# A change to a kernel

A Trainium2 kernel in Tile for eight cores. Each change is traced through the code before it is run; then its result is given, and at the end why.

## The inputs

From the reference program:

~~~python
kernel_name = 'mk_flamingo_gated_d1_seqx_r8_662c69'
~~~

The reference program's inputs, by name, type and shape, before any split over the cores:

~~~text
x: bfloat16 [16, 128, 256]
ctx_2048: bfloat16 [16, 128, 256]
g_xattn: bfloat16 [1]
g_ffn: bfloat16 [1]
L0_xattn_Wq: bfloat16 [256, 256]
L0_xattn_bq: bfloat16 [256]
L0_xattn_Wkv: bfloat16 [256, 512]
L0_xattn_bkv: bfloat16 [512]
L0_xattn_Wp: bfloat16 [256, 256]
L0_xattn_bp: bfloat16 [256]
L0_ffn_router_w: bfloat16 [32, 256]
L0_ffn_expert_bias: bfloat16 [32]
L0_ffn_gate_w: bfloat16 [32, 128, 256]
L0_ffn_up_w: bfloat16 [32, 128, 256]
L0_ffn_down_w: bfloat16 [32, 256, 128]
L0_ffn_shared_gate_w: bfloat16 [128, 256]
L0_ffn_shared_up_w: bfloat16 [128, 256]
L0_ffn_shared_down_w: bfloat16 [256, 128]
~~~

## The kernel

This version passes the check below.

~~~python
import math
import concourse.bass as bass
from concourse import mybir
from concourse.masks import make_identity
F32 = mybir.dt.float32
F16 = mybir.dt.float16
BF = mybir.dt.bfloat16
AF = mybir.ActivationFunctionType
ALU = mybir.AluOpType
AX = mybir.AxisListType
ALLC = ("core_a", "core_b", "hbm")
MAGIC = 12582912.0
LN255 = math.log(255.0)
LN255_HI = 5.5390625
GROUPS = [list(range(8))]
def input_shard_spec():
    return {
        "x": (ALLC, None, None),
        "ctx_2048": (ALLC, None, None),
        "L0_ffn_gate_w": (ALLC, None, None),
        "L0_ffn_up_w": (ALLC, None, None),
        "L0_ffn_down_w": (ALLC, None, None),
    }
def kernel(tc, ins, outs):
    nc = tc.nc
    V, S, G, T = nc.vector, nc.scalar, nc.gpsimd, nc.tensor
    out = outs[0]
    ins = {k: v[:] for k, v in ins.items()}
    with tc.sbuf_pool(name="cst", bufs=1) as cst, tc.sbuf_pool(name="wk", bufs=1) as wk:
        ms = tc.manual_schedule()
        ms.__enter__()
        pk_cm = tc.sbuf_pool(name="pk", bufs=1)
        pk = pk_cm.__enter__()
        ctx_sb = pk.tile([128, 2, 256], BF, name="ctx_sb")
        x_sb = cst.tile([128, 2, 256], BF, name="x_sb")
        wq = pk.tile([128, 2, 256], BF, name="wq")
        wkv = pk.tile([128, 2, 512], BF, name="wkv")
        wp = cst.tile([128, 4, 256], BF, name="wp")
        brow = cst.tile([1, 1024], BF, name="brow")
        gg = cst.tile([128, 2], BF, name="gg")
        rw = cst.tile([32, 256], BF, name="rw")
        eb = cst.tile([1, 32], BF, name="eb")
        wge = pk.tile([128, 5, 256], BF, name="wge")
        wue = pk.tile([128, 5, 256], BF, name="wue")
        wde = pk.tile([128, 5, 2, 128], BF, name="wde")
        nc.sync.dma_start(out=ctx_sb[:], in_=ins["ctx_2048"].rearrange("t p c -> p t c"))
        nc.scalar.dma_start(out=wkv[:], in_=ins["L0_xattn_Wkv"].rearrange("(k p) n -> p k n", p=128))
        nc.sync.dma_start(out=brow[0:1, 0:512], in_=ins["L0_xattn_bkv"][None, :])
        nc.scalar.dma_start(out=x_sb[:], in_=ins["x"].rearrange("t p c -> p t c"))
        nc.sync.dma_start(out=wq[:], in_=ins["L0_xattn_Wq"].rearrange("(k p) n -> p k n", p=128))
        nc.scalar.dma_start(out=wge[:, 0:4, :], in_=ins["L0_ffn_gate_w"].rearrange("e i d -> i e d"))
        nc.sync.dma_start(out=brow[0:1, 512:768], in_=ins["L0_xattn_bq"][None, :])
        nc.scalar.dma_start(out=wue[:, 0:4, :], in_=ins["L0_ffn_up_w"].rearrange("e i d -> i e d"))
        for e in range(4):
            nc.sync.dma_start(out=wde[:, e, :, :], in_=ins["L0_ffn_down_w"][e].rearrange("(b p) i -> p b i", p=128))
        nc.sync.dma_start(out=wge[:, 4, :], in_=ins["L0_ffn_shared_gate_w"])
        nc.sync.dma_start(out=wue[:, 4, :], in_=ins["L0_ffn_shared_up_w"])
        nc.sync.dma_start(out=wde[:, 4, :, :], in_=ins["L0_ffn_shared_down_w"].rearrange("(b p) i -> p b i", p=128))
        nc.sync.dma_start(out=rw[:], in_=ins["L0_ffn_router_w"])
        nc.sync.dma_start(out=eb[:], in_=ins["L0_ffn_expert_bias"][None, :])
        nc.sync.dma_start(out=gg[:, 0:1], in_=ins["g_xattn"][None, :].to_broadcast([128, 1]))
        nc.sync.dma_start(out=gg[:, 1:2], in_=ins["g_ffn"][None, :].to_broadcast([128, 1]))
        nc.sync.dma_start(out=brow[0:1, 768:1024], in_=ins["L0_xattn_bp"][None, :])
        idb = cst.tile([128, 128], BF, name="idb")
        idh = cst.tile([128, 128], F16, name="idh")
        make_identity(nc, idb[:])
        ones_b = cst.tile([128, 128], BF, name="ones_b")
        V.memset(ones_b[:], 1.0)
        ones_r = cst.tile([1, 256], BF, name="ones_r")
        V.memset(ones_r[:], 1.0)
        ones_f = cst.tile([128, 32], F32, name="ones_f")
        V.memset(ones_f[:], 1.0)
        neg1024 = cst.tile([128, 1], F16, name="neg1024")
        V.memset(neg1024[:], -1024.0)
        eps5 = cst.tile([128, 1], F32, name="eps5")
        V.memset(eps5[:], 1e-5)
        kstA = pk.tile([128, 2, 16, 32], F16, name="kstA")
        kstB = pk.tile([128, 2, 16, 32], F16, name="kstB")
        qst1 = pk.tile([128, 2, 16, 32], F16, name="qst1")
        qstA = pk.tile([128, 2, 16, 32], F16, name="qstA")
        qstB = cst.tile([128, 2, 16, 32], F16, name="qstB")
        wvp = pk.tile([128, 2, 16, 32], BF, name="wvp")
        bvp = pk.tile([1, 16, 32], BF, name="bvp")
        V.memset(kstB[:], 0.0)
        V.memset(kstB[:, :, :, 16:20], 1.0)
        G.memset(bvp[:], 0.0)
        G.memset(wvp[:], 0.0)
        V.memset(wp[:], 0.0)
        for j in range(4):
            nc.sync.dma_start(
                out=wp[32 * j : 32 * j + 16, :, :],
                in_=ins["L0_xattn_Wp"].rearrange("(g j d) n -> j d g n", g=4, j=4)[j],
            )
        ctxT = pk.tile([128, 2, 256], BF, name="ctxT")
        xT = pk.tile([128, 2, 256], BF, name="xT")
        vT = pk.tile([128, 4, 256], F32, name="vT")
        vd = pk.tile([128, 4, 256], F16, name="vd")
        vmine = cst.tile([128, 512], F16, name="vmine")
        vall = cst.tile([128, 8 * 512 + 16], F16, name="vall")
        vm1 = cst.tile([128, 4], F32, name="vm1")
        vm8 = cst.tile([128, 8, 4], F32, name="vm8")
        kmine = [cst.tile([128, 512], F16, name=f"kmine{g}") for g in range(4)]
        k0 = [cst.tile([128, 8, 256], F16, name=f"k0_{i}") for i in range(2)]
        kall = [None] + [cst.tile([128, 8, 512], F16, name=f"kall{g}") for g in range(1, 4)]
        def kpart(g, part):
            return k0[part][:] if g == 0 else kall[g][:, :, part * 256 : part * 256 + 256]
        qT1 = cst.tile([128, 4, 256], F16, name="qT1")
        qTA = cst.tile([128, 4, 256], F16, name="qTA")
        wmine = cst.tile([128, 4 * 768], BF, name="wmine")
        wsh = cst.tile([128, 768], BF, name="wsh")
        wall = cst.tile([128, 8, 4 * 768], BF, name="wall")
        rwT = cst.tile([128, 2, 32], BF, name="rwT")
        wsum = pk.tile([128, 512], F32, name="wsum")
        atH = cst.tile([128, 4, 256], F16, name="atH")
        atL = cst.tile([128, 4, 256], F16, name="atL")
        lsv = cst.tile([128, 4], F32, name="lsv")
        scq = cst.tile([128, 32], F32, name="scq")
        V.memset(vall[:, 4096:4112], 0.0)
        stats = wk.tile([128, 2, 6], F32, name="stats")
        mv = wk.tile([128, 2, 2], F32, name="mv")
        lnv = wk.tile([128, 2], F32, name="lnv")
        rstd = wk.tile([128, 2], F32, name="rstd")
        nmean = wk.tile([128, 2], F32, name="nmean")
        nmr = wk.tile([128, 2], F32, name="nmr")
        cvl = wk.tile([128, 4], F32, name="cvl")
        cv8 = wk.tile([128, 8, 4], F32, name="cv8")
        nmagic = wk.tile([128, 1], F32, name="nmagic")
        tg = cst.tile([128, 2], F32, name="tg")
        vmx = wk.tile([128, 4], F32, name="vmx")
        vrs = wk.tile([128, 4], F32, name="vrs")
        magic = wk.tile([128, 1], F32, name="magic")
        y_sb = [cst.tile([128, 256], BF, name=f"y_sb{t}") for t in range(2)]
        y_all = [cst.tile([128, 8, 256], BF, name=f"y_all{t}") for t in range(2)]
        x2 = [cst.tile([128, 256], F32, name=f"x2_{t}") for t in range(2)]
        hT = [cst.tile([128, 2, 128], F16, name=f"hT{t}") for t in range(2)]
        ebb = cst.tile([128, 32], F32, name="ebb")
        mhalf = cst.tile([128, 1], F32, name="mhalf")
        pbc = [cst.tile([128, 32, 128], F16, name=f"pbc{t}") for t in range(2)]
        pdr = [tc.dram_tile([32, 128], F16, name=f"pdr{t}") for t in range(2)]
        coll = tc.collective(
            replica_groups=GROUPS,
            shared_outs=[vm8[:], cv8[:], vall[:, 0:4096], wall[:]] + [k_[:] for k_ in k0 + kall[1:]] + [y_[:] for y_ in y_all],
            sems=11,
        )
        cc = coll.__enter__()
        def th(t):
            return t.rearrange("p t h d -> p (t h) d")
        def bc16(sc):
            return sc.unsqueeze(2).to_broadcast([128, 32, 16])
        pa_cm = tc.psum_pool(name="pa", bufs=1)
        pa = pa_cm.__enter__()
        def bank(shape, dtype):
            return pa.tile(shape, dtype, name="st", bufs=4)
        def s1_bank(shape, dtype):
            return pa.tile(shape, dtype, name="s1", bufs=3)
        G.tensor_copy(wvp[:, :, :, 0:16], wkv[:, :, 256:512].rearrange("p k (h d) -> p k h d", d=16))
        G.tensor_copy(bvp[0:1, :, 0:16], brow[0:1, 256:512].rearrange("p (h d) -> p h d", d=16))
        S.preload_act_table_set("natural_log_exp_and_others")
        pt = bank([128, 2, 256], BF)
        for k in range(2):
            for t in range(2):
                T.transpose(pt[:, k, t * 128 : t * 128 + 128], ctx_sb[:, t, k * 128 : k * 128 + 128], idb[:])
        V.tensor_copy(ctxT[:], pt[:])
        psk = bank([128, 2, 256], F32)
        for t in range(2):
            for k in range(2):
                T.matmul(psk[:, t, :], ctxT[:, k, t * 128 : t * 128 + 128], wkv[:, k, 0:256], start=(k == 0), stop=False)
            T.matmul(psk[:, t, :], ones_r[0:1, 0:128], brow[0:1, 0:256], start=False, stop=True)
        V.tensor_copy(idh[:], idb[:])
        for t in range(2):
            V.bn_stats(stats[:, t, :], x_sb[:, t, :])
            V.bn_aggr(mv[:, t, :], stats[:, t, :])
        V.tensor_scalar(nmean[:], mv[:, :, 0], -1.0, None, op0=ALU.mult)
        S.activation(lnv[:], mv[:, :, 1], AF.Ln, bias=eps5[:], scale=1.0)
        S.activation(rstd[:], lnv[:], AF.Exp, scale=-0.5)
        ptx = bank([128, 2, 256], BF)
        for k in range(2):
            for t in range(2):
                T.transpose(ptx[:, k, t * 128 : t * 128 + 128], x_sb[:, t, k * 128 : k * 128 + 128], idb[:])
        S.copy(xT[:], ptx[:])
        psw = bank([128, 512], F32)
        for k in range(2):
            T.matmul(psw[:, 0:256], ones_b[:], wq[:, k, :], start=(k == 0), stop=(k == 1))
        T.matmul(psw[:, 256:512], ones_r[0:1, 0:128], brow[0:1, 512:768], start=True, stop=True)
        S.copy(wsum[:], psw[:])
        qc = pk.tile([128, 2, 256], F32, name="qc")
        G.tensor_tensor(nmr[:], nmean[:], rstd[:], op=ALU.mult)
        for t in range(2):
            G.tensor_scalar(qc[:, t, :], wsum[:, 0:256], nmr[:, t : t + 1], 0.0, op0=ALU.mult, op1=ALU.add)
            G.tensor_tensor(qc[:, t, :], qc[:, t, :], wsum[:, 256:512], op=ALU.add)
        psq = bank([128, 2, 256], F32)
        for t in range(2):
            for k in range(2):
                T.matmul(psq[:, t, :], xT[:, k, t * 128 : t * 128 + 128], wq[:, k, :], start=(k == 0), stop=(k == 1))
        psv = [bank([128, 2, 256], F32) for _ in range(2)]
        for g in range(4):
            wv = [wvp[:, k, 4 * g : 4 * g + 4, :].rearrange("p h d -> p (h d)") for k in range(2)]
            for k in range(2):
                T.matmul(psv[g // 2][:, g % 2, :], wv[k], ctxT[:, k, :], start=(k == 0), stop=False)
            T.matmul(
                psv[g // 2][:, g % 2, :],
                bvp[0:1, 4 * g : 4 * g + 4, :].rearrange("p h d -> p (h d)"),
                ones_r[0:1, :],
                start=False,
                stop=True,
            )
        def w_prep(e, mk):
            pw = mk([128, 768], BF)
            for b in range(2):
                T.transpose(pw[:, b * 128 : b * 128 + 128], wge[:, e, b * 128 : b * 128 + 128], idb[:])
                T.transpose(pw[:, 256 + b * 128 : 384 + b * 128], wue[:, e, b * 128 : b * 128 + 128], idb[:])
                T.transpose(pw[:, 512 + b * 128 : 640 + b * 128], wde[:, e, b, :], idb[:])
            dst = wmine[:, e * 768 : e * 768 + 768] if e < 4 else wsh[:]
            S.copy(dst, pw[:])
        def quant_rows(src, tag):
            am = pk.tile([128, 32], F32, name="am" + tag)
            sc = pk.tile([128, 32], F32, name="sc" + tag)
            rs = pk.tile([128, 32], F32, name="rs" + tag)
            t1 = pk.tile([128, 32, 16], F32, name="t1" + tag)
            s3 = src.rearrange("p t (h d) -> p (t h) d", d=16)
            V.tensor_reduce(am[:], s3, op=ALU.max, axis=AX.X, apply_absolute_value=True)
            V.tensor_scalar(sc[:], am[:], 1.0 / 127.0, 1e-8, op0=ALU.mult, op1=ALU.max)
            V.reciprocal(rs[:], sc[:])
            V.tensor_tensor(t1[:], s3, bc16(rs[:]), op=ALU.mult)
            V.tensor_scalar(t1[:], t1[:], MAGIC, MAGIC, op0=ALU.add, op1=ALU.subtract)
            return t1, sc
        t1k, sck = quant_rows(psk[:], "k")
        kd = pk.tile([128, 32, 16], F32, name="kd")
        V.tensor_tensor(kd[:], t1k[:], bc16(sck[:]), op=ALU.mult)
        S.copy(th(kstA[:])[:, :, 0:16], kd[:])
        G.tensor_copy(th(kstB[:])[:, :, 0:16], kd[:])
        qf = pk.tile([128, 2, 256], F32, name="qf")
        def q_bias(t):
            V.scalar_tensor_tensor(qf[:, t, :], psq[:, t, :], rstd[:, t : t + 1], qc[:, t, :], op0=ALU.mult, op1=ALU.add)
        q_bias(0)
        V.tensor_tensor(th(kstA[:])[:, :, 16:32], kd[:], th(kstA[:])[:, :, 0:16], op=ALU.subtract)
        q_bias(1)
        G.memset(qstB[:], 0.0)
        G.memset(qstB[:, :, :, 18], LN255_HI)
        G.memset(qstB[:, :, :, 19], LN255 - LN255_HI)
        G.memset(magic[:], MAGIC)
        G.memset(nmagic[:], -MAGIC)
        def k_piece(g):
            ptk = s1_bank([128, 512], F16) if g == 0 else bank([128, 512], F16)
            for i, st in enumerate((kstA, kstB)):
                for t in range(2):
                    T.transpose(
                        ptk[:, i * 256 + t * 128 : i * 256 + t * 128 + 128],
                        st[:, t, 4 * g : 4 * g + 4, :].rearrange("p h d -> p (h d)"),
                        idh[:],
                    )
            if g == 0:
                for i in range(2):
                    S.copy(kmine[0][:, 256 * i : 256 * i + 256], ptk[:, 256 * i : 256 * i + 256])
                    cc.remote_dma_broadcast_einops(
                        k0[i][:], kmine[0][:, 256 * i : 256 * i + 256], remote_sem=cc.sems[(1, 10)[i]], repeat="R p f -> S p R f"
                    )
                return
            S.copy(kmine[g][:], ptk[:])
            cc.remote_dma_broadcast_einops(kall[g][:], kmine[g][:], remote_sem=cc.sems[1 + g], repeat="R p f -> S p R f")
        k_piece(0)
        w_prep(0, s1_bank)
        t1q, sq_ = quant_rows(qf[:], "q")
        S.copy(th(qst1[:])[:, :, 0:16], t1q[:])
        V.tensor_copy(th(qst1[:])[:, :, 16:32], t1q[:])
        V.tensor_scalar(scq[:], sq_[:], 0.25, None, op0=ALU.mult)
        for j in range(2):
            V.tensor_reduce(vm1[:, 2 * j : 2 * j + 2], psv[j][:], op=ALU.max, axis=AX.X, apply_absolute_value=True)
        cc.remote_dma_broadcast_einops(vm8[:], vm1[:], remote_sem=cc.sems[0], repeat="R p f -> S p R f")
        qd = pk.tile([128, 32, 16], F32, name="qd")
        G.tensor_tensor(qd[:], t1q[:], bc16(scq[:]), op=ALU.mult)
        def q_transposes(st, dst):
            for g0, g1 in ((0, 1), (1, 4)):
                ptq = (s1_bank if g0 == 0 and st is qst1 else bank)([128, (g1 - g0) * 256], F16)
                for g in range(g0, g1):
                    for t in range(2):
                        T.transpose(
                            ptq[:, (g - g0) * 256 + t * 128 : (g - g0) * 256 + t * 128 + 128],
                            st[:, t, 4 * g : 4 * g + 4, :].rearrange("p h d -> p (h d)"),
                            idh[:],
                        )
                S.copy(dst[:, g0:g1, :].rearrange("p g t -> p (g t)"), ptq[:])
        q_transposes(qst1, qT1)
        k_piece(1)
        for j in range(2):
            S.copy(vT[:, 2 * j : 2 * j + 2, :], psv[j][:])
        def q_rest1():
            for h_ in range(2):
                S.copy(th(qstA[:])[:, :, 16 * h_ : 16 * h_ + 16], qd[:])
            G.tensor_tensor(th(qstB[:])[:, :, 0:16], qd[:], th(qstA[:])[:, :, 0:16], op=ALU.subtract)
        def q_rest2():
            q_transposes(qstA, qTA)
        def v_scale():
            cc.wait_inc(cc.sems[0], 16, acquire=[vm8[:]])
            V.tensor_reduce(vmx[:], vm8[:].rearrange("p r c -> p c r"), op=ALU.max, axis=AX.X)
            V.tensor_scalar(vmx[:], vmx[:], 1.0 / 127.0, 1e-8, op0=ALU.mult, op1=ALU.max)
            V.reciprocal(vrs[:], vmx[:])
            for g in range(4):
                G.tensor_scalar(vT[:, g, :], vT[:, g, :], vrs[:, g : g + 1], MAGIC, op0=ALU.mult, op1=ALU.add)
        def v_acc():
            for g in range(4):
                S.activation(vd[:, g, :], vT[:, g, :], AF.Identity, bias=nmagic[:], accum_out=cvl[:, g : g + 1])
            S.activation(lsv[:], vmx[:], AF.Ln)
        def v_send():
            ptv = bank([128, 2, 4, 4, 32], F16)
            for t in range(2):
                for g in range(4):
                    T.transpose(ptv[:, t, g].rearrange("p h d -> p (h d)"), vd[:, g, t * 128 : t * 128 + 128], idh[:])
            S.copy(
                vmine[:].rearrange("p (a d) -> p a d", d=16), ptv[:].rearrange("p t g h d -> p (t g h) d")[:, :, 0:16]
            )
            cc.remote_dma_broadcast_einops(
                vall[:, 0:4096].rearrange("p (r f) -> p r f", r=8), vmine[:], remote_sem=cc.sems[5], repeat="R p f -> S p R f"
            )
            cc.remote_dma_broadcast_einops(cv8[:], cvl[:], remote_sem=cc.sems[9], repeat="R p f -> S p R f")
        def w_send():
            cc.remote_dma_broadcast_einops(wall[:], wmine[:], remote_sem=cc.sems[6], repeat="R p f -> S p R f")
            prw = bank([128, 2, 32], BF)
            for k in range(2):
                T.transpose(prw[:, k, :], rw[:, k * 128 : k * 128 + 128], idb[0:32, 0:32])
            S.copy(rwT[:], prw[:])
        def gates1():
            G.tensor_scalar(tg[:], gg[:], -2.0, 80.0, op0=ALU.mult, op1=ALU.min)
        def gates2():
            S.activation(tg[:], tg[:], AF.Exp)
        def gates3():
            G.tensor_scalar(tg[:], tg[:], 1.0, 1.0, op0=ALU.mult, op1=ALU.add)
        def gates4():
            V.reciprocal(tg[:], tg[:])
            G.tensor_scalar(tg[:], tg[:], 2.0, -1.0, op0=ALU.mult, op1=ALU.add)
        cv = wk.tile([128, 4], F32, name="cv")
        qms, reds, accs, ers = {}, {}, {}, {}
        blocks = [(t, g) for t in range(2) for g in range(4)]
        units = [(t, g, qu, hl) for t, g in blocks for qu in range(4) for hl in range(4)]
        def s1_mm(u):
            t, g, qu, hl = units[u]
            rows = slice(32 * hl, 32 * hl + 32)
            ps = s1_bank([128, 512], F32)
            T.matmul(
                ps[:],
                qT1[rows, g, t * 128 : t * 128 + 128],
                kpart(g, 0)[rows, 2 * qu : 2 * qu + 2, :],
                start=True,
                stop=True,
                tile_position=(32 * hl, 0),
            )
            return ps
        def s1_red(u, ps):
            t, g, qu, hl = units[u]
            if u % 16 == 0:
                reds[t, g] = wk.tile([128, 4, 4], F32, name="red", bufs=2)
            V.tensor_reduce(reds[t, g][:, hl, qu : qu + 1], ps[:], op=ALU.max, axis=AX.X)
            if u % 16 == 15:
                nm = wk.tile([128, 4], F32, name="nm", bufs=2)
                V.tensor_reduce(nm[:], reds[t, g][:], op=ALU.max, axis=AX.X, negate=True)
                hs = slice(4 * g, 4 * g + 4)
                G.tensor_tensor(nm[:], nm[:], scq[:, t * 16 + 4 * g : t * 16 + 4 * g + 4], op=ALU.mult)
                G.tensor_copy(qstB[:, t, hs, 16], nm[:])
                G.tensor_tensor(qstB[:, t, hs, 17], nm[:], qstB[:, t, hs, 16], op=ALU.subtract)
                pend.append((t, g))
        pend = []
        def qm_flush():
            while pend:
                t, g = pend.pop(0)
                qms[t, g] = wk.tile([128, 128], F16, name="qm", bufs=3)
                ptm = bank([128, 128], F16)
                T.transpose(ptm[:], qstB[:, t, 4 * g : 4 * g + 4, :].rearrange("p h d -> p (h d)"), idh[:])
                S.copy(qms[t, g][:], ptm[:])
        def cv_fin():
            cc.wait_inc(cc.sems[9], 16, acquire=[cv8[:]])
            V.tensor_reduce(cv[:], cv8[:].rearrange("p r c -> p c r"), op=ALU.add, axis=AX.X)
            V.tensor_scalar(cv[:], cv[:], -1024.0, None, op0=ALU.mult)
        later, act_q = [], []
        acc = pa.tile([128, 256], F32, name="acc")
        def pv(t, g, q4, part):
            e, r = ers[t, g, q4]
            for kk in (2 * part, 2 * part + 1):
                kt = q4 * 4 + kk
                for hl in range(4):
                    v0 = kt * 256 + 16 * (4 * g + hl)
                    T.matmul(
                        acc[32 * hl : 32 * hl + 32, 0:128],
                        vall[:, v0 : v0 + 32],
                        r[:, hl, kk * 128 : kk * 128 + 128],
                        start=(kt == 0),
                        stop=(kt == 15),
                        tile_position=(0, 32 * hl),
                        skip_group_check=True,
                    )
            for kk in ((0,), (1, 2, 3))[part]:
                kt = q4 * 4 + kk
                for hl in range(4):
                    T.matmul(
                        acc[32 * hl : 32 * hl + 32, 128:256],
                        ones_f[:],
                        e[:, hl, kk * 128 : kk * 128 + 128],
                        start=False,
                        stop=(kt == 15),
                        tile_position=(0, 32 * hl),
                        skip_group_check=True,
                    )
            if q4 == 3 and part == 1:
                ls = ab.tile([128, 128], F32, name="ls", bufs=2)
                rc = ab.tile([128, 128], F32, name="rc", bufs=2)
                ov = ab.tile([128, 128], F32, name="ov", bufs=2)
                tq = slice(t * 128, t * 128 + 128)
                if (t, g) == (1, 3):
                    S.activation(ls[:], acc[:, 128:256], AF.Ln)
                    S.activation(rc[:], ls[:], AF.Exp, scale=-1.0, bias=lsv[:, g : g + 1])
                    V.scalar_tensor_tensor(ov[:], acc[:, 0:128], cv[:, g : g + 1], rc[:], op0=ALU.add, op1=ALU.mult)
                    V.tensor_copy(atH[:, g, tq], ov[:])
                    V.tensor_tensor(atL[:, g, tq], ov[:], atH[:, g, tq], op=ALU.subtract)
                    return
                asb = ab.tile([128, 256], F32, name="asb", bufs=2)
                S.copy(asb[:], acc[:])
                act_q.append(lambda: S.activation(ls[:], asb[:, 128:256], AF.Ln))
                act_q.append(lambda: S.activation(ov[:], asb[:, 0:128], AF.Identity, bias=cv[:, g : g + 1]))
                def last():
                    S.activation(rc[:], ls[:], AF.Exp, scale=-1.0, bias=lsv[:, g : g + 1])
                    later.append(lambda E: E.tensor_tensor(ov[:], ov[:], rc[:], op=ALU.mult))
                    later.append(lambda E: E.tensor_copy(atH[:, g, tq], ov[:]))
                    later.append(lambda E: E.tensor_tensor(atL[:, g, tq], ov[:], atH[:, g, tq], op=ALU.subtract))
                act_q.append(last)
        def mid_hops(t, mbank):
            P = {}
            if t == 0:
                G.memset(mhalf[:], -0.5)
            tq = slice(t * 128, t * 128 + 128)
            def wtile(shape, dtype, name):
                P[name] = wk.tile(shape, dtype, name=name + str(t))
                return P[name]
            def h0():
                pso = mbank([128, 256], F32)
                P["pso"] = pso
                for g in range(4):
                    T.matmul(pso[:], atH[:, g, tq], wp[:, g, :], start=(g == 0), stop=False)
                    T.matmul(pso[:], atL[:, g, tq], wp[:, g, :], start=False, stop=False)
                T.matmul(pso[:], ones_r[0:1, 0:128], brow[0:1, 768:1024], start=False, stop=True)
                if t == 0:
                    pbe = mbank([128, 32], F32)
                    T.matmul(pbe[:], ones_r[0:1, 0:128], eb[:], start=True, stop=True)
                    V.tensor_copy(ebb[:], pbe[:])
            def h1():
                st2 = wtile([128, 6], F32, "st2")
                mv2 = wtile([128, 2], F32, "mv2")
                rs2 = wtile([128, 1], F32, "rs2")
                hf = wtile([128, 256], F32, "hf")
                hh = wtile([128, 256], F16, "hh")
                hl_ = wtile([128, 256], F16, "hl_")
                V.bn_stats(st2[:], x2[t][:])
                V.bn_aggr(mv2[:], st2[:])
                S.activation(rs2[:], mv2[:, 1:2], AF.Ln, bias=eps5[:])
                S.activation(rs2[:], rs2[:], AF.Exp, scale=-0.5)
            def h1b():
                rs2, mv2, hf, hh, hl_ = (P[n_] for n_ in ("rs2", "mv2", "hf", "hh", "hl_"))
                V.tensor_scalar(hf[:], x2[t][:], mv2[:, 0:1], rs2[:], op0=ALU.subtract, op1=ALU.mult)
                E = V if t == 0 else G
                E.tensor_copy(hh[:], hf[:])
                E.tensor_tensor(hl_[:], hf[:], hh[:], op=ALU.subtract)
            def h2():
                ph = mbank([128, 2, 2, 128], F16)
                hTl = wtile([128, 2, 128], F16, "hTl")
                for j, src in enumerate((P["hh"], P["hl_"])):
                    for k in range(2):
                        T.transpose(ph[:, j, k, :], src[:, k * 128 : k * 128 + 128], idh[:])
                S.copy(hT[t][:], ph[:, 0])
                S.copy(hTl[:], ph[:, 1])
            def h3():
                psl = mbank([128, 32], F32)
                P["psl"] = psl
                for j, src in enumerate((hT[t], P["hTl"])):
                    for k in range(2):
                        T.matmul(psl[:], src[:, k, :], rwT[:, k, :], start=(j == 0 and k == 0), stop=(j == 1 and k == 1))
                if t == 0:
                    P["psl"] = wtile([128, 32], F32, "lg")
                    V.tensor_copy(P["psl"][:], psl[:])
            def h4():
                ab_ = wtile([128, 32], F32, "ab_")
                ey = wtile([128, 32], F32, "ey")
                S.activation(ab_[:], P["psl"][:], AF.Abs)
                S.activation(ey[:], ab_[:], AF.Exp, scale=-1.0)
            def h5():
                w1 = wtile([128, 32], F32, "w1")
                w2 = wtile([128, 32], F32, "w2")
                sp = wtile([128, 32], F32, "sp")
                V.tensor_scalar(w1[:], P["ey"][:], 1.0, None, op0=ALU.add)
                V.scalar_tensor_tensor(w2[:], w1[:], 1.0, P["ey"][:], op0=ALU.subtract, op1=ALU.subtract)
                V.scalar_tensor_tensor(w2[:], P["psl"][:], 0.0, w2[:], op0=ALU.max, op1=ALU.subtract)
                S.activation(sp[:], w1[:], AF.Ln)
            def h6():
                sp, w2 = P["sp"], P["w2"]
                sco = wtile([128, 32], F32, "sco")
                V.tensor_tensor(sp[:], sp[:], w2[:], op=ALU.add)
                V.tensor_scalar(sp[:], sp[:], 1e-37, None, op0=ALU.max)
                S.activation(sp[:], sp[:], AF.Ln)
                S.activation(sco[:], sp[:], AF.Exp, scale=0.5)
                if t == 1:
                    S.preload_act_table_set("silu_and_others")
            def h6b():
                sco = P["sco"]
                sel_s = wtile([128, 32], F32, "sel_s")
                top = wtile([128, 8], F32, "top")
                pr = wtile([128, 32], F32, "pr")
                ssum = wtile([128, 1], F32, "ssum")
                srec = wtile([128, 1], F32, "srec")
                prh = wtile([128, 32], F16, "prh")
                V.tensor_tensor(sel_s[:], sco[:], ebb[:], op=ALU.add)
                V.max(top[:], sel_s[:])
                V.scalar_tensor_tensor(pr[:], sel_s[:], top[:, 3:4], sco[:], op0=ALU.is_ge, op1=ALU.mult, accum_out=ssum[:])
                V.tensor_scalar(ssum[:], ssum[:], 1e-20, None, op0=ALU.add)
                V.reciprocal(srec[:], ssum[:])
                V.tensor_scalar(prh[:], pr[:], srec[:], None, op0=ALU.mult)
            def h7():
                ppt = mbank([32, 128], F16)
                pT = wtile([32, 128], F16, "pT")
                T.transpose(ppt[:], P["prh"][:], idh[:])
                V.tensor_copy(pT[:], ppt[:])
                nc.sync.dma_start(out=pdr[t][:, :], in_=pT[:])
                nc.sync.dma_start(
                    out=pbc[t][:].rearrange("p e k -> p (e k)"),
                    in_=pdr[t][:, :].rearrange("e k -> (e k)")[None, :].to_broadcast([128, 32 * 128]),
                )
            def h0x():
                V.scalar_tensor_tensor(x2[t][:], P["pso"][:], tg[:, 0:1], x_sb[:, t, :], op0=ALU.mult, op1=ALU.add)
            return [h0, h0x, h1, h1b, h2, h3, h4, h5, h6, h6b, h7]
        cc.wait_inc(cc.sems[1], 16, acquire=[k0[0][:]])
        LEAD = 20
        extra = {
            0: q_rest1, 1: lambda: k_piece(2), 2: gates1, 3: v_scale, 4: lambda: w_prep(1, bank), 6: q_rest2,
            8: v_acc, 9: lambda: w_prep(2, bank), 10: lambda: k_piece(3), 11: lambda: w_prep(3, bank), 13: v_send,
            14: gates2, 15: gates3, 16: lambda: w_prep(4, bank), 17: gates4, 18: w_send,
        }
        nxt = [s1_mm(0), s1_mm(1)]
        for u in range(LEAD):
            if u == 14:
                cc.wait_inc(cc.sems[2], 16, acquire=[kall[1][:]])
            if u + 2 < LEAD:
                nxt.append(s1_mm(u + 2))
            s1_red(u, nxt.pop(0))
            if u in extra:
                extra[u]()
            if u == 18:
                cc.wait_inc(cc.sems[10], 16, acquire=[k0[1][:]])
        cc.wait_inc(cc.sems[5], 16, acquire=[vall[:, 0:4096]])
        pk_cm.__exit__(None, None, None)
        egroups = [list(range(i, i + 4)) for i in range(0, 32, 4)] + [[32]]
        items = [(t, eg) for t in range(2) for eg in egroups]
        NI = len(items)
        cs = {}
        def wsl(e):
            return wsh[:] if e == 32 else wall[:, e // 4, (e % 4) * 768 : (e % 4) * 768 + 768]
        def ffn_mm(k, views):
            t, eg = items[k]
            for j, e in enumerate(eg):
                w = wsl(e)
                for part in range(2):
                    for kk in range(2):
                        T.matmul(
                            views[j][:, part * 128 : part * 128 + 128],
                            w[:, part * 256 + kk * 128 : part * 256 + kk * 128 + 128],
                            hT[t][:, kk, :],
                            start=(kk == 0),
                            stop=(kk == 1),
                        )
        eus = {}
        def early_mm(k, mk):
            eus[k] = [mk([128, 2, 256], F32) for _ in range(2)]
            ffn_mm(k, [eus[k][j // 2][:, j % 2, :] for j in range(4)])
            c = wk.tile([128, 4, 256], F16, name=f"ce{k}")
            cs[k] = (c[:, :, 0:128], c[:, :, 128:256], False, c)
        def early_clip(k, q_):
            V.tensor_scalar(cs[k][3][:, 2 * q_ : 2 * q_ + 2], eus[k][q_][:], 7.0, -7.0, op0=ALU.min, op1=ALU.max)
        with tc.sbuf_pool(name="ab", bufs=1) as ab:
            steps = [(t, g, q4) for t, g in blocks for q4 in range(4)]
            LAG = 2
            uu = LEAD
            qm_flush()
            hops0 = mid_hops(0, bank)
            mid_at = {27: (0, 1, 2), 28: (3,), 29: (4,), 30: (5, 6, 7), 31: (8, 9)}
            for i in range(32 + LAG):
                s1p = []
                def one_unit():
                    u = uu + len(s1p)
                    if u < len(units):
                        s1p.append((u, s1_mm(u)))
                if i in (2, 6):
                    cc.wait_inc(cc.sems[4 if i == 6 else 3], 16, acquire=[kall[3 if i == 6 else 2][:]])
                if i < 32:
                    t, g, q4 = steps[i]
                    e = ab.tile([128, 4, 512], F32, name="e", bufs=3)
                    r = ab.tile([128, 4, 512], F16, name="r", bufs=4)
                    ers[t, g, q4] = (e, r)
                    pst = {hl: bank([128, 512], F32) for hl in (2, 3, 0, 1)}
                    def st_mm(hl, kk, part):
                        rows = slice(32 * hl, 32 * hl + 32)
                        kt = q4 * 4 + kk
                        c0 = (kt % 2) * 128
                        rhs = qTA[rows, g, t * 128 : t * 128 + 128] if part == 0 else qms[t, g][rows, :]
                        T.matmul(
                            pst[hl][:, kk * 128 : kk * 128 + 128],
                            kpart(g, part)[rows, kt // 2, c0 : c0 + 128],
                            rhs,
                            start=(part == 0 and kk == 0),
                            stop=(part == 1),
                            tile_position=(32 * hl, 0),
                            skip_group_check=True,
                        )
                    a_, b_ = (2, 3), (0, 1)
                    one_unit()
                    for kk in range(4):
                        for hl in a_:
                            st_mm(hl, kk, 0)
                        if kk == 0:
                            one_unit()
                    for kk in range(4):
                        for hl in a_:
                            st_mm(hl, kk, 1)
                        for hl in b_:
                            st_mm(hl, kk, 0)
                    for hl in a_:
                        S.activation(e[:, hl, :], pst[hl][:], AF.Exp)
                    if i >= LAG:
                        pv(*steps[i - LAG], 0)
                    one_unit()
                    for kk in range(4):
                        for hl in b_:
                            st_mm(hl, kk, 1)
                    one_unit()
                    for hl in b_:
                        S.activation(e[:, hl, :], pst[hl][:], AF.Exp)
                    if act_q and i % 4 != 3:
                        act_q.pop(0)()
                    E = V if i >= 28 else G
                    G.tensor_scalar(r[:, 2:4], e[:, 2:4], 1.0, 1024.0, op0=ALU.mult, op1=ALU.add)
                    if later:
                        later.pop(0)(E)
                    G.tensor_scalar(r[:, 0:2], e[:, 0:2], 1.0, 1024.0, op0=ALU.mult, op1=ALU.add)
                    if later:
                        later.pop(0)(E)
                for u, ps in s1p:
                    s1_red(u, ps)
                uu += len(s1p)
                if i == 2:
                    cv_fin()
                if i == 32:
                    cc.wait_inc(cc.sems[6], 16, acquire=[wall[:]])
                if i >= LAG:
                    if i >= 32:
                        pv(*steps[i - LAG], 0)
                    pv(*steps[i - LAG], 1)
                if i % 4 == 3:
                    qm_flush()
                    if act_q and i < 32:
                        act_q.pop(0)()
                if i in mid_at:
                    for h_ in mid_at[i]:
                        hops0[h_]()
                if i == 31:
                    while act_q:
                        act_q.pop(0)()
                    while later:
                        later.pop(0)(V)
            H = mid_hops(1, lambda *a: psrc[0](*a))
            psrc = [s1_bank]
            early_mm(0, bank)
            hops0[10]()
            H[0]()
            early_clip(0, 0)
            early_clip(0, 1)
            early_mm(1, bank)
            H[1]()
            H[2]()
            early_clip(1, 0)
            H[3]()
            early_clip(1, 1)
            early_mm(2, s1_bank)
            H[4]()
            early_clip(2, 0)
            early_clip(2, 1)
            assert not act_q and not later
        pa_cm.__exit__(None, None, None)
        with tc.psum_pool(name="pf", bufs=1) as pf, tc.sbuf_pool(name="fb", bufs=1) as fb:
            def mbank(shape, dtype):
                return pf.tile(shape, dtype, name="m", bufs=2)
            seven = fb.tile([128, 2], F32, name="seven")
            V.memset(seven[:, 0:1], 7.0)
            V.memset(seven[:, 1:2], 14.0)
            gus = {}
            def up(k):
                gus[k] = pf.tile([128, 4, 256], F32, name="gu", bufs=3)
                ffn_mm(k, [gus[k][:, j, :] for j in range(4)])
            def clip(k):
                n = len(items[k][1])
                c = fb.tile([128, 4, 256], F16, name="c", bufs=8)
                V.tensor_scalar(c[:, 0:n], gus[k][:, 0:n], 7.0, -7.0, op0=ALU.min, op1=ALU.max)
                cs[k] = (c[:, :, 0:128], c[:, :, 128:256], False)
            def clip_u(k):
                n = len(items[k][1])
                cu = fb.tile([128, 4, 128], F16, name="cu", bufs=4)
                V.tensor_scalar(cu[:, 0:n], gus[k][:, 0:n, 128:256], 7.0, -7.0, op0=ALU.min, op1=ALU.max)
                cs[k] = cu
            def clip_g(k):
                n = len(items[k][1])
                cg = fb.tile([128, 4, 128], F32, name="cg", bufs=4)
                S.activation(cg[:, 0:n], gus[k][:, 0:n, 0:128], AF.Relu, bias=seven[:, 0:1])
                S.activation(cg[:, 0:n], cg[:, 0:n], AF.Relu, scale=-1.0, bias=seven[:, 1:2])
                cs[k] = (cg, cs[k], True)
            a1s, as_, ss, ys = {}, {}, {}, {}
            def silu(k):
                n = len(items[k][1])
                cg, cu, flip = cs[k][0:3]
                ss[k] = fb.tile([128, 4, 128], F16, name="s", bufs=4)
                if flip:
                    S.activation(ss[k][:, 0:n], cg[:, 0:n], AF.Silu, scale=-1.0, bias=seven[:, 0:1])
                else:
                    S.activation(ss[k][:, 0:n], cg[:, 0:n], AF.Silu)
            def prod(k, eng):
                n = len(items[k][1])
                a1s[k] = fb.tile([128, 4, 128], F16, name="a1", bufs=6)
                eng.tensor_tensor(a1s[k][:, 0:n], ss.pop(k)[:, 0:n], cs.pop(k)[1][:, 0:n], op=ALU.mult)
            def mul(k):
                t, eg = items[k]
                if eg[0] == 32:
                    as_[k] = a1s.pop(k)
                    return
                as_[k] = fb.tile([128, 4, 128], F16, name="a", bufs=3)
                V.tensor_tensor(as_[k][:], a1s.pop(k)[:], pbc[t][:, eg[0] : eg[0] + 4, :], op=ALU.mult)
            def down(k):
                t, eg = items[k]
                for j, e in enumerate(eg):
                    if t not in ys:
                        ys[t] = mbank([128, 256], F32)
                    T.matmul(ys[t][:], as_[k][:, j, :], wsl(e)[:, 512:768], start=(e == 0), stop=(e == 32))
                del as_[k]
                if eg[0] == 32:
                    V.scalar_tensor_tensor(y_sb[t][:], ys[t][:], tg[:, 1:2], x2[t][:], op0=ALU.mult, op1=ALU.add)
                    cc.remote_dma_broadcast_einops(
                        y_all[t][:], y_sb[t][:], remote_sem=cc.sems[7 + t], repeat="R p f -> S p R f"
                    )
                    cc.wait_inc(cc.sems[7 + t], 16, acquire=[y_all[t][:]])
                    nc.sync.dma_start(
                        out=out.rearrange("(r t) p c -> p r t c", t=2)[:, :, t, :],
                        in_=y_all[t][:],
                    )
            psrc[0] = mbank
            up(3)
            H[5]()
            H[6]()
            clip_u(3)
            H[7]()
            clip_g(3)
            up(4)
            clip_u(4)
            H[8]()
            clip_g(4)
            up(5)
            clip(5)
            H[9]()
            up(6)
            clip_u(6)
            clip_g(6)
            up(7)
            clip(7)
            on_act = {10, 12, 14}
            up_at = [0, 0, 1, 2, 4, 5, 7, 8, 10, 11]
            on_dve = {2, 5, 8, 11, 13, 15, 17}
            for j in range(NI + 5):
                if j < NI:
                    silu(j)
                if 0 <= j - 3 < NI:
                    mul(j - 3)
                if j < NI and j not in on_dve:
                    prod(j, G)
                if 0 <= j - 1 < NI and j - 1 in on_dve:
                    prod(j - 1, V)
                for k in [8 + i_ for i_, a_ in enumerate(up_at) if a_ == j]:
                    up(k)
                    if k in on_act:
                        clip_u(k)
                        clip_g(k)
                    else:
                        clip(k)
                    if k == 8:
                        H[10]()
                if 0 <= j - 4 < NI:
                    down(j - 4)
        coll.__exit__(None, None, None)
        ms.__exit__(None, None, None)
~~~

## The check

Each version is built for the chip and then run in the instruction-level simulator with its race detector on. The run must end, and the outputs must be finite and agree with the reference within bounds. A version can fail by a data race, a semaphore race, a deadlock, NaN or inf, wrong values, a read of memory that it has not written, or a refusal by the build. The simulator fills memory that was never written with NaN and refuses most reads of bytes that still belong to an earlier tile. Tile gives a tile its slot at its first write; tiles of one tag take their slots in the order in which the code first writes them, while other ready work may be reordered; a deadlock over slots is found when the kernel is built.

## Change 1, to the kernel above

~~~diff
--- before.py
+++ after.py
@@ -454,9 +454,8 @@
             def h1b():
                 rs2, mv2, hf, hh, hl_ = (P[n_] for n_ in ("rs2", "mv2", "hf", "hh", "hl_"))
                 V.tensor_scalar(hf[:], x2[t][:], mv2[:, 0:1], rs2[:], op0=ALU.subtract, op1=ALU.mult)
-                E = V if t == 0 else G
-                E.tensor_copy(hh[:], hf[:])
-                E.tensor_tensor(hl_[:], hf[:], hh[:], op=ALU.subtract)
+                V.tensor_copy(hh[:], hf[:])
+                V.tensor_tensor(hl_[:], hf[:], hh[:], op=ALU.subtract)
             def h2():
                 ph = mbank([128, 2, 2, 128], F16)
                 hTl = wtile([128, 2, 128], F16, "hTl")
@@ -568,6 +567,13 @@
             ffn_mm(k, [eus[k][j // 2][:, j % 2, :] for j in range(4)])
             c = wk.tile([128, 4, 256], F16, name=f"ce{k}")
             cs[k] = (c[:, :, 0:128], c[:, :, 128:256], False, c)
+        def early_copy(k):
+            c = cs[k][3]
+            for q_ in range(2):
+                S.copy(c[:, 2 * q_ : 2 * q_ + 2], eus[k][q_][:])
+        def early_trim(k):
+            c = cs[k][3]
+            V.tensor_scalar(c[:], c[:], 7.0, -7.0, op0=ALU.min, op1=ALU.max)
         def early_clip(k, q_):
             V.tensor_scalar(cs[k][3][:, 2 * q_ : 2 * q_ + 2], eus[k][q_][:], 7.0, -7.0, op0=ALU.min, op1=ALU.max)
         with tc.sbuf_pool(name="ab", bufs=1) as ab:
@@ -634,7 +640,7 @@
                     G.tensor_scalar(r[:, 2:4], e[:, 2:4], 1.0, 1024.0, op0=ALU.mult, op1=ALU.add)
                     if later:
                         later.pop(0)(E)
-                    G.tensor_scalar(r[:, 0:2], e[:, 0:2], 1.0, 1024.0, op0=ALU.mult, op1=ALU.add)
+                    (V if i == 31 else G).tensor_scalar(r[:, 0:2], e[:, 0:2], 1.0, 1024.0, op0=ALU.mult, op1=ALU.add)
                     if later:
                         later.pop(0)(E)
                 for u, ps in s1p:
@@ -670,50 +676,39 @@
             early_mm(1, bank)
             H[1]()
             H[2]()
-            early_clip(1, 0)
+            early_copy(1)
             H[3]()
-            early_clip(1, 1)
+            early_trim(1)
             early_mm(2, s1_bank)
+            early_copy(2)
             H[4]()
-            early_clip(2, 0)
-            early_clip(2, 1)
+            early_trim(2)
             assert not act_q and not later
         pa_cm.__exit__(None, None, None)
         with tc.psum_pool(name="pf", bufs=1) as pf, tc.sbuf_pool(name="fb", bufs=1) as fb:
             def mbank(shape, dtype):
                 return pf.tile(shape, dtype, name="m", bufs=2)
-            seven = fb.tile([128, 2], F32, name="seven")
-            V.memset(seven[:, 0:1], 7.0)
-            V.memset(seven[:, 1:2], 14.0)
             gus = {}
             def up(k):
                 gus[k] = pf.tile([128, 4, 256], F32, name="gu", bufs=3)
                 ffn_mm(k, [gus[k][:, j, :] for j in range(4)])
             def clip(k):
                 n = len(items[k][1])
-                c = fb.tile([128, 4, 256], F16, name="c", bufs=8)
+                c = fb.tile([128, 4, 256], F16, name="c", bufs=12)
                 V.tensor_scalar(c[:, 0:n], gus[k][:, 0:n], 7.0, -7.0, op0=ALU.min, op1=ALU.max)
                 cs[k] = (c[:, :, 0:128], c[:, :, 128:256], False)
-            def clip_u(k):
+            def clip_a(k):
                 n = len(items[k][1])
-                cu = fb.tile([128, 4, 128], F16, name="cu", bufs=4)
-                V.tensor_scalar(cu[:, 0:n], gus[k][:, 0:n, 128:256], 7.0, -7.0, op0=ALU.min, op1=ALU.max)
-                cs[k] = cu
-            def clip_g(k):
-                n = len(items[k][1])
-                cg = fb.tile([128, 4, 128], F32, name="cg", bufs=4)
-                S.activation(cg[:, 0:n], gus[k][:, 0:n, 0:128], AF.Relu, bias=seven[:, 0:1])
-                S.activation(cg[:, 0:n], cg[:, 0:n], AF.Relu, scale=-1.0, bias=seven[:, 1:2])
-                cs[k] = (cg, cs[k], True)
+                c = fb.tile([128, 4, 256], F16, name="c", bufs=12)
+                S.copy(c[:, 0:n], gus[k][:, 0:n])
+                V.tensor_scalar(c[:, 0:n], c[:, 0:n], 7.0, -7.0, op0=ALU.min, op1=ALU.max)
+                cs[k] = (c[:, :, 0:128], c[:, :, 128:256], False)
             a1s, as_, ss, ys = {}, {}, {}, {}
             def silu(k):
                 n = len(items[k][1])
                 cg, cu, flip = cs[k][0:3]
                 ss[k] = fb.tile([128, 4, 128], F16, name="s", bufs=4)
-                if flip:
-                    S.activation(ss[k][:, 0:n], cg[:, 0:n], AF.Silu, scale=-1.0, bias=seven[:, 0:1])
-                else:
-                    S.activation(ss[k][:, 0:n], cg[:, 0:n], AF.Silu)
+                S.activation(ss[k][:, 0:n], cg[:, 0:n], AF.Silu)
             def prod(k, eng):
                 n = len(items[k][1])
                 a1s[k] = fb.tile([128, 4, 128], F16, name="a1", bufs=6)
@@ -746,22 +741,19 @@
             up(3)
             H[5]()
             H[6]()
-            clip_u(3)
+            clip(3)
             H[7]()
-            clip_g(3)
             up(4)
-            clip_u(4)
+            clip_a(4)
             H[8]()
-            clip_g(4)
             up(5)
             clip(5)
             H[9]()
             up(6)
-            clip_u(6)
-            clip_g(6)
+            clip_a(6)
             up(7)
             clip(7)
-            on_act = {10, 12, 14}
+            on_act = {9, 10, 11, 12, 13, 14, 15}
             up_at = [0, 0, 1, 2, 4, 5, 7, 8, 10, 11]
             on_dve = {2, 5, 8, 11, 13, 15, 17}
             for j in range(NI + 5):
@@ -776,8 +768,7 @@
                 for k in [8 + i_ for i_, a_ in enumerate(up_at) if a_ == j]:
                     up(k)
                     if k in on_act:
-                        clip_u(k)
-                        clip_g(k)
+                        clip_a(k)
                     else:
                         clip(k)
                     if k == 8:
~~~

### Trace

1. The diff, in order.
 - `h1b`: `hh` and `hl_` move from G to V for t=1.
 - `early_copy`/`early_trim` are new: S copies `eus[k][q_]` (PSUM) into `ce{k}` (F16), then V clips `ce{k}` in place.
 - i == 31: the write of `r[:, 0:2]` moves from G to V.
 - The tail uses the new pair for k=1 and k=2.
 - `seven`, `clip_u`, `clip_g` and the tags `cu`, `cg` go; tag `c` grows from 8 to 12 buffers; `clip_a` is new.
 - `silu` loses its flip branch.
 - The pre-loop calls change, and `on_act` becomes {9..15}.

2. `h1b`. For t=1, V writes `hf`, then `hh`, then `hl_ = hf - hh`, one after another on one engine. The page states that same-engine read-after-write needs a semaphore, but Tile tracks RAW and places it; t=0 already takes this V path. Readers are the transposes in `h2`, called at `H[4]` after `H[3]`. The operands are SBUF, legal on V.

3. i == 31. `r` has bufs=4, so step 31 takes the slot of step 27. G writes `r[:, 2:4]` first, V now writes `r[:, 0:2]`: disjoint halves. Can V overwrite `r` of step 27 while a matmul still reads it? Its last reader is `pv(*steps[27], 1)` at i=29. V's write needs the exps of step 31 in `e[:, 0:2]`, which need `st_mm` of i=31, issued on T after that pv. The Trainium skill's TensorE page states that matmuls complete in program order. So V is behind the old reader, apart from Tile's release. The new reader, pv of step 31, comes at i=33.

4. Can V at i=31 close a cycle? V waits for S exps, which wait for T, which waits for `pst` banks freed by earlier exps (one of them by V's `tensor_copy` of `psl` in `hops0[5]` at i=30), and for pv at `steps[29]`, whose `r` was written by G. Units run out after (128-20)/4 = 27 steps, so no `s1_red` stands behind this V instruction. Later V work (`later`, `hops0[8]`, `hops0[9]`) feeds only later code. Every dependence points backward in code order.
 Values: e*1+1024 computed in fp32 and written as F16 rounds to integers in 1024..2047 on V as intended on G. Nothing changes numerically that the page supports.

5. Tail in `pa`. Tag `st` (4): `early_mm(0)` takes 2, `hops0[10]` takes 1 (`ppt`), `early_mm(1)` takes 2. The fifth needs one of the older ones released; the copy of `ppt` in `hops0[10]` and `early_clip(0, 0)` both come earlier. Tag `s1` (3): `pso` of `H[0]`, two of `early_mm(2)`, then `ph` of `H[4]`. `ph` needs `pso` back; `h0x` in `H[1]` is its last reader, long before.
 Is `ce1` written before it is trimmed? `early_copy(1)` writes indices 0:2 and 2:4 from both banks, covering all [4,256]; `early_trim(1)` follows and Tile orders S before V. `early_copy(2)` likewise precedes `early_trim(2)`. `cs[k][3]` is `c`, set in `early_mm`.

6. Could S block? `early_copy(1)` follows `rs2` activations, which need V `bn_aggr`; V's `early_clip(1, ...)` is gone, so V reaches `h1b` without waiting on it. `early_copy(2)` needs T `early_mm(2)`, which needs only `hT[0]`, `wall` and the two free `s1` slots. `h2` transposes come after on T and need `hh`/`hl_`; V's `early_trim(1)` before needs S copy 1 only. No cycle. Copying four banks out by S also releases them before `pa_cm.__exit__`, so `pf` gets clean release dependencies.

7. Removed names. `seven` was read in `clip_g` and in the flip branch; both are gone. `flip` is still unpacked, unused. Every `cs[k]` now has at least three entries with a real pair: k=0..2 from `early_mm`, 3..17 from `clip` or `clip_a`. `prod` takes `cs.pop(k)[1]`, which is `c[:, :, 128:256]`. The half-built `cs[k] = cu` no longer exists. For k=3, 4, 6 the flip formula silu(7 - cg) is replaced by silu of a directly clipped gate, the same quantity.

8. `clip_a`. S reads `gus[k][:, 0:n]`, F32 over two banks (4 KiB per partition), and writes F16 to SBUF, so the narrow-write PSUM rule does not apply. Two-bank reads in one instruction are supported by the Trainium skill's advanced-details page. V then clips F16 in place: input and output coincide exactly, no partial overlap. Rounding then clipping equals clipping then rounding since 7 is exact in F16. Could F16 overflow? Only beyond 65504 for a projection of a normalised row, and even an infinity would be clipped by min/max to 7; remaining doubt is only a builder or simulator check.
 Gates of these items are now F16 where `cg` was F32; items 0..2, 5 and 7 already used F16 gates, so the error class is unchanged.

9. Slots of `c`: 15 allocations, k=3..17, against 12. k=15 (`up_at[7]`=8, j=8) needs one slot back: k=3 is last read by `prod(3, G)` at j=3. k=16 (j=10) needs a second: k=4 is last read at j=4. k=17 (j=11) needs a third: k=5 is last read on V, emitted at j=6. All earlier in code.
 Space: 12·2048 = 24576 B, against 8·2048 + 4·1024 + 4·2048 = 28672 B before; it shrinks.

10. `gu` slots: 3·2 banks plus `m` 2 = 8. `up(12)` at j=4 waits for the S copy of k=9, queued at j=0; `up(17)` at j=11 waits for k=14 at j=7. At j=0: `silu(0)`, `prod(0, G)`, `up(8)`, `clip(8)`, `H[10]`, `up(9)`, `clip_a(9)`. V's trim waits S copy, S copy waits T `up`, and T's earlier `down` waits older V `mul`. At j=8, `up(15)` stands behind `down(3)` (j=7), which needs `mul(3)` on V (j=6). Backward throughout. `silu(k)` at j=k always finds its clip: the latest is k=9 at j=0, k=17 at j=11.
 n=1 items are k=8 and 17, both outside `on_act`, writing and reading `0:1` alike.

11. Tables: copies appear between Ln/Exp and after `preload_act_table_set("silu_and_others")`; the Trainium skill's ScalarE page says copy is in every set. Relu's removal takes nothing away. `H[8]` still ends Ln/Exp work before any `silu`. No semaphore of the collective is touched.

12. Weighing: no fault is found. The riskiest new access is V's write to the half of `r` shared with G at i=31; `S.activation(e[:, hl, :], pst[hl][:], AF.Exp)` behind the in-order matmuls closes it. The slot order is the second, closed by `prod(3, G)` at j=3 ahead of `up(15)` at j=8. The forecast is a pass.

Verdict before the run: it passes the check (chance of passing: 90 in 100).

### Result

The version passed the check.

## Why change 1 passed

A near version deadlocked:

~~~text
concourse.bass_interp.DeadlockException: Deadlock detected!
Tile c_3856 (needed by I-3857, InstTensorCopy from kernel.py::703) is waiting for a slot of tag 'c' (without tag= or offset=, a tile's tag is its name) of pool 'fb' (bufs=8); all of that tag's slots are held by c_3671, c_3697, c_3723, c_3754, c_3774, c_3785, c_3810, c_3834.
If the tiles on a line above must be live at the same time, raise bufs= for their tag or give some of them another tag.
Core 0, ins I-3858, InstTensorScalarPtr from kernel.py::704 deadlocked waiting for instruction I-3857, InstTensorCopy from kernel.py::703 to complete in instruction I-3858
[cut]
~~~

From that version to this one:

~~~diff
--- before.py
+++ after.py
@@ -695,10 +695,10 @@
             def clip(k):
                 n = len(items[k][1])
-                c = fb.tile([128, 4, 256], F16, name="c", bufs=8)
+                c = fb.tile([128, 4, 256], F16, name="c", bufs=12)
                 V.tensor_scalar(c[:, 0:n], gus[k][:, 0:n], 7.0, -7.0, op0=ALU.min, op1=ALU.max)
                 cs[k] = (c[:, :, 0:128], c[:, :, 128:256], False)
             def clip_a(k):
                 n = len(items[k][1])
-                c = fb.tile([128, 4, 256], F16, name="c", bufs=8)
+                c = fb.tile([128, 4, 256], F16, name="c", bufs=12)
                 S.copy(c[:, 0:n], gus[k][:, 0:n])
                 V.tensor_scalar(c[:, 0:n], c[:, 0:n], 7.0, -7.0, op0=ALU.min, op1=ALU.max)
~~~

The likeliest break is tag `c`. After the change all of k=3..17 draw from it, and its slots are freed only by `silu` and `prod`. Before the loop k=3..7 take five slots; j=0 adds 8 and 9, j=1 adds 10, and j=2 adds 11. That makes nine live tiles, because k=3 is read only at j=3.

The near version kept `bufs=8`. Its message shows eight `c` tiles holding every slot while an InstTensorCopy needs a ninth; that is `S.copy` of `clip_a(11)`: by the hunk below the message, line 703 is the `S.copy` in `clip_a`, and the ninth `c` tile in code order is k=11. The copy sits on S at j=2, ahead of `silu(3)` at j=3, and `tc.manual_schedule()` makes each engine issue its instructions in the order written. So under that schedule S waits for a slot that only work behind it can lead to freeing.

`bufs=12` prevents this. k=3..14 fit without reuse, and k=15 at j=8 takes the slot of k=3, whose last reader `prod(3, G)` stands at j=3. k=16 and k=17 need two more slots back; k=4 and k=5 are read last at j=4 and j=6. Counted in code order, at most nine need be live, so nine slots should do (not run).

The deciding rule, a tile waits, when all of its tag's slots are held, until an older tile of its tag is released, comes from the message. In the kernel before the change eight slots sufficed because k=3, 4, 6, 10, 12 and 14 used `cu` and `cg` instead.

The trace in hindsight. The forecast was right. Step 9 decided it: fifteen allocations against twelve slots, with k=15 reusing k=3 after j=3. It did not count that nine tiles are live at j=2, which is why eight slots fail, and step 12 ranked this risk second behind the half of `r` at i=31. The pass settles, for the simulator and these inputs, the doubt in step 8 over an F16 overflow before the clip and a possible builder check; it settles nothing about the chip.

To carry over. When a change sends more items through one tile tag ahead of a consuming loop, count how many are live before the first one is freed, and check whether the engine that waits for the next slot also has the freeing work queued behind it.
